# A change to a kernel

A Trainium2 kernel in raw Bass. Each change is traced through the code before it is run; then its result is given, and at the end why.

## The inputs

The reference program's inputs, by name, type and shape:

~~~text
x: float32 [2, 1024, 256]
ctx_1024: float32 [2, 77, 256]
L0_attn_Wq: float32 [256, 1024]
L0_attn_Wk: float32 [256, 1024]
L0_attn_Wv: float32 [256, 1024]
L0_attn_Wo: float32 [1024, 256]
L0_attn_W_feat: float32 [64, 128]
L0_xattn_Wq: float32 [256, 256]
L0_xattn_Wk: float32 [256, 256]
L0_xattn_Wv: float32 [256, 256]
L0_xattn_lambda_q1: float32 [8]
L0_xattn_lambda_q2: float32 [8]
L0_xattn_lambda_k1: float32 [8]
L0_xattn_lambda_k2: float32 [8]
L0_ffn_gate_w: float32 [16, 256]
L0_ffn_e_bias: float32 [16]
L0_ffn_gate_proj: float32 [16, 128, 256]
L0_ffn_up_proj: float32 [16, 128, 256]
L0_ffn_down_proj: float32 [16, 256, 128]
L0_ffn_shared_gate_w: float32 [128, 256]
L0_ffn_shared_up_w: float32 [128, 256]
L0_ffn_shared_down_w: float32 [256, 128]
~~~

## The kernel

This version passes the check below. Parts that the changes do not touch are left out, as marked.

~~~python
import itertools
from collections import deque
from contextlib import ExitStack
from functools import partial
import numpy as np
import concourse.bass as bass
from concourse import mybir
ALU = mybir.AluOpType
ACT = mybir.ActivationFunctionType
AX = mybir.AxisListType
F32 = mybir.dt.float32
F16 = mybir.dt.float16
I32 = mybir.dt.int32
U8 = mybir.dt.uint8
P = 128
B, S, D = 2, 1024, 256
CTX = 77
H, HD, NF = 16, 64, 128
PAIRS = H // 2
XHALVES, XD = 32, 8
XV = 16
NE, INTER, NGROUP, PER_GROUP, TOPK_GROUP, TOPK = 16, 128, 4, 4, 2, 4
SCALING = 2.5
LN_EPS = 1e-5
EPS = 1e-6 * NF
LAMBDA_INIT = 0.8
W_SCALE = 64.0
TB = 512
NT = TB // P
NBLK = B * S // TB
BLK_PER_BATCH = S // TB
KD = D // P
V1 = HD + 1
GH = 4
NG = XHALVES // GH
GN = GH * CTX
GC = 3
CHUNKS = NG * GC
RING = 2 * GC
LAG = 4
STAGED = 3
MAX_SCALE = 64.0
GV = GH * (XV + 1)
EXPERTS = NE + 1
GU = 2 * D
FW = GU + D
ROOT_STEPS = 12
DENSE = NBLK - 1
GROUPS = ((0, 1, 2),)
NGRP = len(GROUPS)
GROUP_OF = {b: g for g, blocks in enumerate(GROUPS) for b in blocks}
TOKENS = [len(blocks) * TB for blocks in GROUPS]
REGION = [t + P for t in TOKENS]
TILES = [2 * -(-(t * TOPK // P + NE - 1) // 2) for t in TOKENS]
PAIRS_OF = [t // 2 for t in TILES]
FIRST_BLOCKS = GROUPS[0][:-1]
LOADED = 16
ROUND = 1.5 * 2 ** 23
EARLY = (len(FIRST_BLOCKS) * TB * TOPK - NE * (P - 1)) // P // LOADED * LOADED
TABLES = ((0, EARLY), (EARLY, TILES[0]))
SPARE = [t - n * TOPK // P for t, n in zip(TILES, TOKENS)]
ROWS = [NE * r + s * P for r, s in zip(REGION, SPARE)]
TILE_BASE = [sum(TILES[:g]) for g in range(NGRP)]
PAIR_BASE = [sum(PAIRS_OF[:g]) for g in range(NGRP)]
PER_E, PER_R = 4, 2
RW = D + 2 * NE
NOWHERE = TOPK * max(TOKENS)
NOWHERES = NE + max(SPARE)
XG, YB, YG = 8, 3, 3
DR = 3
WROW = 64
COLS = 64
PIECE = 512
UP, DOWN = 2, 4
def weighs(b, last_chunk):
    return [("weigh", b, m) for g in range(NG) if last_chunk == GC * g + GC - 1 for m in (2 * g, 2 * g + 1)]
ATT = dict(project=(-2.194, -1.194), turn_keys=(1.648, 2.648), q_features=0.8, k_features=0.9, attend=(1.6999, 2.6999),
           state=(2.7, 3.7), output=(3.7, 4.7), turn_output=5.629, values_0=-0.391, values_1=0.185)
CHAIN = dict(first=3.86, first_d=0.011, out=4.03, out_d=0.204, norm1=4.79, turn=5.51, queries=5.52, scores=6.373,
             scores_d=0.068, maxima=9.38, probs=9.86, probs_d=0.164, norm2=14.298, cross=15.35, gate=15.7,
             route0=16.61, up=17.419, route1=16.75, route2=19.495, down=18.22, route3=21.62, prefix=22.36,
             dispatch=23.98, keep=25.463, table=27.507, dispatch_d=0.3)
CHAIN_2 = dict(first=3.234, first_d=0.034, out=4.173, out_d=0.158, norm1=4.657, turn=5.662, queries=6.036,
               scores=6.832, scores_d=0.067, maxima=9.097, probs=9.702, probs_d=0.134, norm2=14.199, cross=14.914,
               gate=16.543, route0=16.553, up=17.799, route1=17.339, route2=19.33, down=19.539, route3=19.34,
               prefix=19.709, dispatch=20.949, keep=20.959, table=20.969, dispatch_d=0.025)
HOLD = dict(values=0.285, project=0.65, turn_keys=0.342, q_features=0.754, state=0.5, attend=0.427, turn_output=0.51,
            k_features=0.49, output=0.486, project_out=0.237, turn_stream=0.182, queries=0.86, scores=0.5,
            turn_maxima=0.309, probs=0.564, weigh=0.5, turn_cross=0.5, gate=0.494, shared_up=0.23, shared_down=0.612,
            prefix=1.23, pack=0.49, weights=1.416, tile_turn=0.958, tile_up=0.454, tile_down=0.297, dense_gate=0.408,
            dense_up=0.411, dense_weigh=0.86)
MISC = dict(clear_d=0.6, values=0.6, values_d=0.05, split=-0.8, split_d=0.2, context=0.5, keys=4.126, tail=8.0, setup=-0.661, setup_d=1.0, load_x=2.087, split_x=-5.327, load_stream=12.607,
            experts_0=-7.44, experts_1=0.934, rows_in=-2.436, up=1.92, down=3.6)
def schedule():
    jobs = []
    def put(when, kind, b, n):
        jobs.append((when, len(jobs), (kind, b, n)))
    for n in range(0, 2 * NT, 2):
        put(-9, "values", 0, n)
    put(-9, "project", 0, 0)
    put(-9, "project", 0, 1)
    for c in range(NT):
        put(MISC["values"] + c * MISC["values_d"], "values", 0, 2 * c + 1)
    for i in range(6):
        put(MISC["split"] + i * MISC["split_d"], "split", 0, 7 + i)
    put(MISC["context"], "context", 0, 0)
    last = H * NBLK + 4
    for b in range(NBLK):
        for n in range(H):
            t = H * b + n
            pair = t - n % 2
            if t >= 2:
                put(pair + ATT["project"][n % 2], "project", b, n)
            for kind in ("turn keys", "state", "attend"):
                put(pair + ATT[kind.replace(" ", "_")][n % 2], kind, b, n)
            if n % 2 == 0:
                put(t + ATT["q_features"], "q features", b, n)
                put(t + ATT["k_features"], "k features", b, n)
            put(pair + ATT["output"][n % 2], "output", b, n)
        for n in range(PAIRS):
            put(H * b + 2 * n + ATT["turn_output"], "turn output", b, n)
        if b:
            for c in range(NT):
                put(H * b - NT + c + ATT["values_0"], "values", b, 2 * c)
                put(H * b + NT - 1 + c + ATT["values_1"], "values", b, 2 * c + 1)
            put(H * b + MISC["split_x"], "split x", b, 0)
        if b + 1 < NBLK:
            put(H * b + MISC["load_x"], "load x", b + 1, 0)
        put(H * b + MISC["load_stream"], "load stream", b, 0)
        if b % BLK_PER_BATCH == 0:
            put(H * b + 1.97 + H, "load context", b, 0)
        if b != DENSE:
            chain_jobs(put, H * (b + 1), b, CHAIN if b + 1 < DENSE else CHAIN_2)
    for n in range(NE * len(GROUPS[0]) + SPARE[0]):
        put(H + 2.98 + n * MISC["clear_d"], "clear", 0, n)
    for t in range(EXPERTS + 1):
        put(MISC["setup"] + t * MISC["setup_d"], "setup", 0, t)
    put(H * NBLK + MISC["experts_0"], "experts", 0, 0)
    put(H * NBLK + MISC["experts_1"], "experts", 0, 1)
    put(H * NBLK + MISC["keys"], "load keys", DENSE, 0)
    end_jobs(put, H * NBLK + MISC["tail"])
    for c in range(NT):
        put(4 * H * NBLK, "total", DENSE, c)
    put(4 * H * NBLK, "norm3", DENSE, 0)
    return [(when, job) for when, _, job in sorted(jobs)]
def chain_jobs(put, start, b, at):
    for n in range(NT):
        if n % 2 == 0:
            put(start + at["first"] + n // 2 * at["first_d"], "project first", b, n // 2)
        put(start + at["out"] + n * at["out_d"], "project out", b, n)
    put(start + at["norm1"], "norm1", b, 0)
    for n in range(2):
        put(start + at["turn"], "turn stream", b, n)
    for n in range(KD):
        put(start + at["queries"], "queries", b, n)
    for n in range(NT * NG):
        put(start + at["scores"] + (n // 4 * 4 + 3 if b == DENSE else n) * at["scores_d"], "scores", b, n)
    put(start + at["maxima"], "turn maxima", b, 0)
    for n in range(CHUNKS + LAG):
        when = start + at["probs"] + n * at["probs_d"]
        if n < CHUNKS:
            put(when, "probs", b, n)
        if n >= LAG:
            for _, _, m in weighs(b, n - LAG):
                put(when, "weigh", b, m)
    put(start + at["norm2"], "norm2", b, 0)
    for n in range(2):
        put(start + at["cross"], "turn cross", b, n)
        put(start + at["up"], "shared up", b, n)
        put(start + at["down"], "shared down", b, n)
    put(start + at["gate"], "gate", b, 0)
    for n in range(4):
        put(start + at[f"route{n}"], "route", b, n)
    if b == DENSE:
        put(start + at["weights"], "weights", b, 0)
    else:
        put(start + at["prefix"], "prefix", b, 0)
        for n in range(NT * TOPK):
            put(start + at["dispatch"] + n * at["dispatch_d"], "dispatch", b, n)
        put(start + at["keep"], "keep", b, 0)
        if b == FIRST_BLOCKS[-1]:
            put(start + at["prefix"], "table", 0, 0)
            put(start + at["prefix"] + 2, "pack", 0, 0)
        if b == GROUPS[GROUP_OF[b]][-1]:
            put(start + at["table"], "table", 0, 1)
END = dict(first=-4.321, first_d=0.2, out=-3.608, out_d=0.617, norm1=-0.273, turn=-0.263, queries=-0.064,
           scores=-0.054, scores_d=0.211, maxima=7.925, probs=9.352, probs_d=0.226, norm2=17.932, cross=19.565,
           gate=20.582, route0=20.715, up=21.293, route1=20.908, route2=21.704, down=22.55, route3=21.714,
           weights=23.547, dense=23.612, dense_d=2.121, dense_2=1.322, pick=0.895, keep=2.005, sum=5.091, sums=37.0,
           sums_d=1.0, sums_n=0.402, early=-3.421, early_d=1.1, late=5.6, late_d=1.05, pack=0.0)
def tile_time(k):
    early = EARLY // 2
    return END["early"] + k * END["early_d"] if k < early else END["late"] + (k - early) * END["late_d"]
def end_jobs(put_at, at):
    def put(when, kind, b, n):
        put_at(at + when, kind, b, n)
    for k in range(PAIRS_OF[0]):
        when, pace = tile_time(k), END["early_d"] if k < EARLY // 2 else END["late_d"]
        put(when + MISC["rows_in"], "rows in", 0, k)
        put(when, "tile turn", 0, k)
        put(when + MISC["up"] * pace, "tile up", 0, k)
        put(when + MISC["up"] * pace, "tile keep", 0, k)
        put(when + MISC["down"] * pace, "tile down", 0, k)
    put(END["pack"], "pack", 0, 1)
    chain_jobs(put, 0, DENSE, END)
    when = END["dense"]
    for e in range(NE):
        put(when, "dense gate", DENSE, e)
        put(when, "dense up", DENSE, e)
        put(when + END["pick"], "dense weigh", DENSE, e)
        put(when + END["keep"], "dense keep", DENSE, e)
        put(when + END["sum"], "dense down", DENSE, e)
        when += END["dense_d"] if when < tile_time(PAIRS_OF[0] - 1) + 1 + MISC["down"] else END["dense_2"]
    first = [(bb, c) for bb in GROUPS[0] for c in range(NT)]
    for i, (bb, c) in enumerate(first):
        put(END["sums"] + i * END["sums_d"], "fetch", bb, c)
        put(END["sums"] + (i + 2) * END["sums_d"], "combine", bb, c)
        if c == NT - 1:
            put(END["sums"] + (i + 2) * END["sums_d"] + END["sums_n"], "norm3", bb, 0)
CHAIN_KINDS = ("project_first", "project_out", "norm1", "turn_stream", "queries", "scores", "turn_maxima", "probs",
               "weigh", "norm2", "turn_cross", "gate", "shared_up", "shared_down", "route")
def job_bank(kind, b, n):
    if kind == "weigh":
        return (kind, b, n // 2)
    if kind == "project first":
        return ("project out", b, n)
    if kind == "project out":
        return (kind, b, n // 2)
    return (kind, b, n)
ON_PSUM = ("values", "project", "turn keys", "q features", "state", "attend", "turn output", "k features", "output",
           "project first", "project out", "turn stream", "queries", "scores", "turn maxima", "probs", "weigh", "turn cross", "gate",
           "shared up", "shared down", "prefix", "pack", "weights", "tile turn", "tile up", "tile down", "dense gate",
           "dense up", "dense weigh")
KEY_BANK, VALUE_BANK = 6, 7
FIRST_BANKS = NT
TOTAL_BANKS = (6, 7)
def allot(timed):
    bank_at = {}
    kept = (KEY_BANK, VALUE_BANK)
    open_sums = []
    free_at = [-H + 0.001 * i for i in range(8)]
    for i, (when, (kind, b, n)) in enumerate(timed):
        if kind == "q features" and (b, n) == (0, 4):
            kept = ()
        if (kind, b) == ("shared down", DENSE):
            kept = TOTAL_BANKS
            bank_at[kind, b, n] = TOTAL_BANKS[n]
        elif kind in ON_PSUM:
            keys = [job_bank(kind, b, n)]
            if kind in ("q features", "k features"):
                keys.append((kind, b, n + 1))
            for key in keys:
                if key not in bank_at:
                    bank_at[key] = min((i for i in range(8) if i not in kept and i not in open_sums),
                                       key=lambda i: free_at[i])
                free_at[bank_at[key]] = when + HOLD[key[0].replace(" ", "_")] + 0.00001 * i
            if kind == "project first":
                open_sums.append(bank_at[key])
            if kind == "project out" and n % 2 == 1:
                open_sums.remove(bank_at[key])
    return bank_at
LATER = dict(
    sync={},
    gpsimd={},
    scalar={},
    vector={},
    tensor={})
def engine_order(timed, engine):
    later = LATER[engine]
    def when(i):
        at, (kind, b, n) = timed[i]
        name = kind.replace(" ", "_")
        if b == DENSE and name in CHAIN_KINDS:
            name += "_last"
        return at + later.get(name, 0.0), i
    return [timed[i][1] for i in sorted(range(len(timed)), key=when)]
class Signal:
    def __init__(self, sem, per, unit, base=0):
        self.sem, self.per, self.unit, self.base = sem, per, unit, base
    def after(self, base, per):
        return Signal(self.sem, per, self.unit, base)
    def __call__(self, block, n):
        return self.sem, self.base + (block * self.per + n) * self.unit
def decoder_layer(nc, x, xT, ctxT, wq, wk, wv, wo, wfeat, xwqT, xwkT, xwvT, lam_q1, lam_q2, lam_k1,
                  lam_k2, gate_wT, e_bias, ffn_w, out):
    with ExitStack() as stack:
        def sb(name, shape, dt=F32):
            return stack.enter_context(nc.sbuf_tensor(name, shape, dt))
        def signal(name, per=1, unit=1):
            return Signal(stack.enter_context(nc.semaphore(name)), per, unit)
        TIMED = schedule()
        ORDER = {engine: engine_order(TIMED, engine) for engine in LATER}
        LATE = set(ORDER["scalar"][ORDER["scalar"].index(("gate", DENSE, 0)) + 1:])
        w_qkv = sb("w_qkv", [P, 3 * 2 * KD * H * HD], F16)
        WN = 2 * KD * H * HD
        w_q, w_k, w_v = (w_qkv[:, WN * i:WN * (i + 1)].rearrange("p (a k c) -> p a k c", a=2, k=KD) for i in range(3))
        w_o = sb("w_o", [P, 2, PAIRS, D], F16)
        w_xq = sb("w_xq", [P, 2, KD, D], F16)
        w_gate = sb("w_gate", [P, 2, KD, NE], F16)
# ... lines 300 to 313 left out
        pack_r = sb("pack_r", [P, max(TILES) // PER_R])
        pick = sb("pick", [WROW + NE, NE], F16)
        shift = sb("shift", [P, NT])
        start_i = sb("start_i", [P, NGRP, NE], I32)
# ... lines 318 to 340 left out
        def carve(mem, pos, cols):
            pos[0] += cols
            return mem[:, pos[0] - cols:pos[0]]
# ... lines 344 to 347 left out
        att = carve(attn_mem, at, 3 * NT * P).rearrange("p (r c t) -> p r c t", r=3, c=NT)
        state = sb("state", [P, H, V1])
        run = sb("run", [P, 2, NT - 1, V1])
        den = sb("den", [P, 2, NT, 1])
# ... lines 352 to 416 left out
        TE, TR = sum(TILES) // PER_E, sum(TILES) // PER_R
# ... lines 418 to 435 left out
        VEXT = XV * (XV + 1)
# ... lines 437 to 441 left out
        own_row = sb("own_row", [P, GH, 1])
        kb_last = state[:, :, :].rearrange("p h v -> p (h v)")[:, 0:KD * GN].bitcast(F16).rearrange("p (n a c) -> p n a c", n=KD,
                                                                                                  a=2)
        e_high = w_qkv[:, 0:NE * GU].rearrange("p (e c) -> p e c", e=NE)
# ... lines 446 to 450 left out
        at = [0]
        xg = carve(attn_mem, at, XG * 2 * RW).rearrange("p (r j c) -> p r j c", r=XG, j=2)
        xgT = carve(attn_mem, at, 3 * 2 * KD * P).bitcast(F16).rearrange("p (r a t) -> p r a t", r=3, a=2)
        hid = carve(attn_mem, at, 3 * 2 * P).rearrange("p (r t) -> p r t", r=3)
        hidT = carve(attn_mem, at, 3 * 2 * P).bitcast(F16).rearrange("p (r a t) -> p r a t", r=3, a=2)
# ... lines 456 to 462 left out
        wT = xv[0:WROW + NE, :, :, :].rearrange("p g c v -> p (g c v)").bitcast(F16)[:, 0:TB]
        sums = [yT_stage[:, 1024 * r:1024 * r + 1024].rearrange("p (t d) -> p t d", t=NT) for r in range(2)]
        banks = [stack.enter_context(nc.psum_tensor(f"ps{i}", [P, 512], F32)) for i in range(8)]
        BANK = allot(TIMED)
        def bank_of(kind, b, n):
            return banks[BANK[job_bank(kind, b, n)]]
        high_rows = (slice(0, HD), slice(HD, P))
        def stream_cols(j):
            return slice(2 * P * j, 2 * P * (j + 1))
        kb_scr = nc.dram_tensor("kb_blocks", [P, KD, 2, GN], F16, kind="Internal").ap()
        up_scr = nc.dram_tensor("up_split", [2, P, NE, GU], F16, kind="Internal").ap()
        down_scr = nc.dram_tensor("down_split", [2, P, NE, D], F16, kind="Internal").ap()
        xk_scr = nc.dram_tensor("xk_blocks", [B, 96, NG, GN], F16, kind="Internal").ap()
        xv_scr = nc.dram_tensor("xv_blocks", [B, P, NG, GC, GV], F32, kind="Internal").ap()
        sum_scr = nc.dram_tensor("sums", [NBLK, P, NT, D], F32, kind="Internal").ap()
        rows_in = [nc.dram_tensor(f"rows_in{g}", [ROWS[g], RW], F32, kind="Internal").ap() for g in range(NGRP)]
        rows_out = [nc.dram_tensor(f"rows_out{g}", [NOWHERE + NOWHERES * P, D], F32, kind="Internal").ap() for g in range(NGRP)]
# ... lines 480 to 546 left out
        for half in range(2):
# ... lines 548 to 554 left out
            if half == 0:
                FEAT_PIECE = len(pieces)
                pieces.append((None, None, None, full_stage[:, 0:NF]))
        FIRST_V, FIRST_Q, FIRST_K, LAST_V, LAST_Q, LAST_K = 1, 3, 5, 8, 10, 12
        QKV_PIECES = len(pieces) - 1
# ... lines 560 to 567 left out
        LATE_PIECES = len(pieces) - QKV_PIECES - 1
        w_loaded = [signal(f"loaded{n}", 1, 16) for n in range(len(pieces))]
        yg_loaded = [w_loaded[XG + r].after(16, 1) for r in range(YG)]
        xg_loaded = [w_loaded[r].after(32 if r == FEAT_PIECE else 16, 2) for r in range(XG)]
        def piece_stage(n):
            like, mem = pieces[n][1], pieces[n][3]
            return mem.rearrange("p (k n) -> p k n", k=like.shape[1]) if len(like.shape) == 3 else mem
        def value_turn(b, n):
            return NT * (n % 2) + n // 2 + 1
        def split_to(e):
            return sh_w[:, :, :] if e == 0 else fs_out[:, e % 2, :, :]
        def loaded(engine, table, most):
            _, values = nc.values_load_multi_w_load_instructions(
                table, engines=[engine], min_val=0, max_val=most,
                skip_runtime_bounds_check_because="counts of tokens bound the row, a minimum bounds the expert")
            return values
        def pair_id(grp, k):
            return PAIR_BASE[grp] + k
        CONSTS = 14 + NGRP + 11 + PER_E + PER_R + 2
        block = stack.enter_context(nc.Block())
        @block.sync
        def _(sp):
            def load_piece(n):
                if n == FEAT_PIECE:
                    for parity in range(2):
                        rows = slice(HD * parity, HD * parity + HD)
                        sp.dma_start(pieces[n][3][rows, :], wfeat).then_inc(w_loaded[n].sem, 16)
                else:
                    sp.dma_start(piece_stage(n), pieces[n][0]).then_inc(w_loaded[n].sem, 16)
            key_parts, value_parts = [], []
            for b in range(B):
                for m in range(KD):
                    for part, row in ((0, 0), (0, 32), (1, 64)):
                        for q in range(4):
                            key_parts.append((xk_scr[b, row:row + 32, 4 * m + q, :],
                                              kb_hl[32 * q:32 * q + 32, KD * b + m, part, :]))
                for j in range(GH):
# ... lines 605 to 614 left out
            n_ctx = len(ctx_parts)
            def load_context(b):
                sp.dma_start(xk[0:96, :, 0:GN], xk_scr[b]).then_inc(xkv_placed.sem, 16)
                sp.dma_start(xv[:, :, :, :], xv_scr[b]).then_inc(xkv_placed.sem, 16)
            def setup(e):
                if e < EXPERTS:
                    if e >= 2:
# ... lines 622 to 643 left out
                if e == EXPERTS:
                    sp.wait_ge(*ctx_stored(0, n_ctx))
                    sp.wait_ge(*xk_const(0, NG))
                    load_context(0)
            for k in range(KD):
                sp.dma_start(x_stage[:, k, :], xT[:, k, 0:TB]).then_inc(xs_first[k].sem, 16)
# ... lines 650 to 660 left out
            for b in range(B):
                sp.dma_start(xv_scr[b], xv[:, :, :, :]).then_inc(zero_stored.sem, 16)
            for n, keys in ((QKV_PIECES + 1, FIRST_K), (QKV_PIECES + 2, LAST_K)):
                sp.wait_ge(*w_high(0, keys + 1))
                sp.wait_ge(*w_low(0, keys + 1))
                load_piece(n)
            for kind, b, n in ORDER["sync"]:
                if kind == "setup":
                    setup(n)
                elif kind == "clear":
                    if n == 0:
# ... lines 672 to 675 left out
                    else:
                        i, skip = len(GROUPS[0]) - 1, n - NE * len(GROUPS[0]) + 1
                        first, size = NE * REGION[0] + P * (skip - 1), P
                    sp.dma_start(rows_in[0][first:first + size, :].rearrange("(k p) d -> p k d", p=P),
                                 zero_row[:, skip:skip + RW].unsqueeze(1).to_broadcast([P, size // P, RW])
                                 ).then_inc(cleared[i].sem, 16)
                elif kind == "load x":
# ... lines 683 to 685 left out
                    else:
                        sp.wait_ge(*x_high(b - 1, 1))
                        sp.wait_ge(*x_low(b - 1, 1))
                    sp.dma_start(x_stage[:, :, :], xT[:, :, bass.ts(b, TB)]).then_inc(xs_loaded.sem, 16)
                elif kind == "load stream":
                    if b >= 2:
                        sp.wait_ge(*scattered[b - 2](0, NT * TOPK))
                        sp.wait_ge(*summed(b - 2, 2))
                    sp.dma_start(stream[:, b % 2, :, :], x[:, b, :, :]).then_inc(xin_loaded.sem, 16)
                elif kind == "load context":
                    if b + BLK_PER_BATCH < NBLK + 1 and b > 0:
                        sp.wait_ge(*weighed(b - 1, 2 * NG))
                        load_context(b // BLK_PER_BATCH)
                elif kind == "queries" and n == KD - 1:
                    sp.wait_ge(*xq_high(b, KD))
                    for part, row in ((0, 0), (1, 32)):
                        if part:
                            sp.wait_ge(*xq_low(b, KD))
                        for q in range(4):
                            sp.dma_start(xq[row:row + 32, q:NG:4, :], xq_hl[32 * q:32 * q + 32, part, :, :]
                                         ).then_inc(xq_placed.sem, 16)
                elif kind == "keep" and b < NBLK - 1:
                    sp.wait_ge(*summed(b, 2))
                    sp.dma_start(sum_scr[b], acc[:, :, :]).then_inc(sum_stored.sem, 16)
                elif kind == "load keys":
                    sp.wait_ge(*o_done(NBLK - 1, H))
                    sp.wait_ge(*run_ready(NBLK - 1, H))
                    sp.dma_start(kb_last, kb_scr).then_inc(xkv_placed.sem, 16)
                elif kind == "experts":
                    if n == 0:
                        sp.wait_ge(*v_done(NBLK - 1, 2 * NT))
                        sp.wait_ge(*fs_stored[0](0, (EXPERTS - 1) // 2 * 2))
                        sp.wait_ge(*fs_stored[1](0, (EXPERTS - 1) // 2 * 2))
                        sp.dma_start(d_high, down_scr[0]).then_inc(e_loaded.sem, 16)
                    else:
                        sp.wait_ge(*p_done(NBLK - 1, H))
                        sp.dma_start(e_high, up_scr[0]).then_inc(e_loaded.sem, 16)
                        sp.dma_start(d_low, down_scr[1]).then_inc(e_loaded.sem, 16)
                        sp.wait_ge(*kf_done(NBLK - 1, PAIRS))
                        sp.dma_start(e_low, up_scr[1]).then_inc(e_loaded.sem, 16)
                elif kind == "rows in":
                    i = pair_id(b, n)
                    if n == 0:
                        for bb in FIRST_BLOCKS:
                            sp.wait_ge(*scattered[bb](0, NT * TOPK))
                    if 2 * n == EARLY:
                        sp.wait_ge(*scattered[GROUPS[b][-1]](0, NT * TOPK))
                        sp.wait_ge(*cleared[-1](0, NE + SPARE[b]))
                    if i == 0:
                        sp.wait_ge(*o_done(NBLK - 1, H))
                        sp.wait_ge(*run_ready(NBLK - 1, H))
                    if i >= XG:
                        sp.wait_ge(*t_kept(0, i - XG + 1))
                    if 2 * n in (0, EARLY):
                        sp.wait_ge(*table_ready(0, 1 if n == 0 else 2))
                    if 2 * n % LOADED == 0:
                        t = (TILE_BASE[b] + 2 * n) // PER_R
                        rows_of = loaded(mybir.EngineType.SP, row_i[0:1, t:t + LOADED // PER_R], 256 ** PER_R - 1)
                    for j in range(2):
                        m = (2 * n + j) % LOADED
                        row = nc.s_assert_within(rows_of[m // PER_R] // 256 ** (m % PER_R) % 256 * P, 0, ROWS[b] - P,
                                                 skip_runtime_bounds_check_because="counts of tokens bound the row")
                        sp.dma_start(xg[:, i % XG, j, :], rows_in[b][bass.ds(row, P), :]
                                     ).then_inc(xg_loaded[i % XG].sem, 16)
                elif kind == "fetch":
                    i = NT * b + n
                    blocks = GROUPS[GROUP_OF[b]]
                    if (b, n) == (blocks[0], 0):
                        pairs = PAIR_BASE[GROUP_OF[b]] + len(range(PAIRS_OF[GROUP_OF[b]]))
                        for r in range(YB):
                            sp.wait_ge(*yb_sent[r](len(range(r, pairs, YB)), 0))
                    if i >= YG:
                        sp.wait_ge(*folded(0, i - YG + 1))
                    first = TOPK * (TB * blocks.index(b) + P * n)
                    sp.dma_start(yg[i % YG], rows_out[GROUP_OF[b]][first:first + TOPK * P, :].rearrange(
                        "(p k) d -> p k d", k=TOPK)).then_inc(yg_loaded[i % YG].sem, 16)
                    if n == 0 and b < NBLK - 1:
                        if b >= 2:
                            sp.wait_ge(*out_stored[b % 2](0, b // 2))
                        sp.wait_ge(*sum_stored(b, 1))
                        sp.dma_start(sums[b % 2], sum_scr[b]).then_inc(sum_loaded[b % 2].sem, 16)
                elif kind == "norm3":
                    sp.wait_ge(*normed[2](b, NT))
                    done = acc[:, :, :] if b == NBLK - 1 else sums[b % 2]
                    sp.dma_start(out[:, b, :, :], done).then_inc(out_stored[b % 2].sem, 16)
            for r in range(2):
                sp.wait_ge(*out_stored[r](0, NBLK // 2))
        @block.gpsimd
        def _(pool):
            pool.memset(ident[:, :], 0.0).then_inc(consts.sem, 1)
            pool.memset(causal[:, :, :], 1.0).then_inc(consts.sem, 1)
            pool.memset(carry[:, :, :], 1.0).then_inc(consts.sem, 1)
            pool.memset(before_g[:, :, :], 1.0).then_inc(consts.sem, 1)
            pool.memset(own_half[:, :], 1.0).then_inc(consts.sem, 1)
            pool.memset(tri[:, :], 1.0).then_inc(consts.sem, 1)
            pool.memset(ones[:, :], 1.0).then_inc(consts.sem, 1)
            pool.iota(count_i[:, :], [[1, TOPK]], base=1, channel_multiplier=0).then_inc(consts.sem, 1)
            pool.iota(tile_i[:, :], [[1, 1]], base=0, channel_multiplier=1).then_inc(consts.sem, 1)
            pool.memset(pack_e[:, :], 0.0).then_inc(consts.sem, 1)
            pool.memset(pack_r[:, :], 0.0).then_inc(consts.sem, 1)
            pool.memset(pick[:, :], 0.0).then_inc(consts.sem, 1)
            for g in range(NGRP):
                pool.iota(start_i[:, g, :], [[REGION[g], NE]], base=0, channel_multiplier=0).then_inc(consts.sem, 1)
# ... lines 789 to 827 left out
            for first in (0, WROW):
                pool.wait_ge(consts.sem, done)
                pool.affine_select(out=pick[:, :], in_=pick[:, :], compare_op=ALU.not_equal, fill=1.0, base=-first,
                                   pattern=[[-1, NE]], channel_multiplier=1).then_inc(consts.sem, 1)
                done += 1
            def key_blocks(m):
                part = xk[:, 2 * m:2 * m + 2, :]
                pool.memset(part, 0.0).then_inc(xk_const.sem, 1)
                pool.wait_ge(*xk_const(0, 2 * m + 1))
                own = part[:, :, 0:GN].rearrange("p g (j n) -> p g j n", j=GH)
                pool.affine_select(out=own, in_=own, compare_op=ALU.not_equal, fill=-MAX_SCALE,
                                   base=-96 - 2 * m * GH, pattern=[[-GH, 2], [-1, GH], [0, CTX]],
                                   channel_multiplier=1).then_inc(xk_const.sem, 1)
            for kind, b, n in ORDER["gpsimd"]:
                if kind == "setup" and 4 <= n < 4 + NG // 2:
                    key_blocks(n - 4)
                elif kind == "project":
                    pool.wait_ge(*p_sq(b, n + 1))
                    parts = qk[:, n % 2, n // 2 % 2, :, :]
                    pool.tensor_tensor(parts[:, 3, :], square[:, n % 2, :], parts[:, 2, :],
                                       ALU.subtract).then_inc(p_sql.sem, 1)
                elif kind == "weigh" and n % 2 == 1:
                    g = n // 2
                    pool.wait_ge(*xo_kept(b, g + 1))
# ... lines 852 to 855 left out
                    pool.tensor_tensor(stream[:, b % 2, :, cols], stream[:, b % 2, :, cols],
                                       xsum[:, g % 2, :, :].rearrange("p (c h) d -> p c (h d)", c=NT),
                                       ALU.add).then_inc(xo_added.sem, 1)
                elif kind == "dispatch":
                    if n == 0:
                        pool.wait_ge(*slots_ready(b, 1))
                        i = GROUPS[0].index(b)
                        pool.wait_ge(*cleared[i](0, NE if i + 1 < len(GROUPS[0]) else NE + SPARE[0]))
                    pool.indirect_dma_start(
                        rows_in[GROUP_OF[b]], bass.IndirectOffsetOnAxis(ap=slot_i[:, b, n:n + 1], axis=0),
                        row_mem[:, b % 2, n // TOPK, :], None).then_inc(scattered[b].sem, 16)
                elif kind == "tile down":
                    i = pair_id(b, n)
                    pool.wait_ge(*t_kept(0, i + 1))
                    for j in range(2):
                        pool.indirect_dma_start(
                            rows_out[b], bass.IndirectOffsetOnAxis(ap=dest[:, i % YB, j:j + 1], axis=0),
                            yb[:, i % YB, j, :], None).then_inc(yb_sent[i % YB].sem, 16)
                elif kind == "combine":
                    i = NT * b + n
                    four = yg[i % YG]
# ... lines 877 to 879 left out
                    pool.tensor_tensor(four[:, 0, :], four[:, 0, :], four[:, 1, :], ALU.add).then_inc(paired.sem, 1)
                elif kind == "dense keep":
                    pool.wait_ge(*dn_high(0, n + 1))
                    pool.tensor_tensor(dense_hT[:, n % DR, 1, :], dense_h[:, n % DR, :], dense_hT[:, n % DR, 0, :],
                                       ALU.subtract).then_inc(dn_low.sem, 1)
        @block.scalar
        def _(act):
            def keep_values(b, n):
                act.wait_ge(*v_done(b, value_turn(b, n)))
                if b:
                    act.wait_ge(*o_done(b - 1, H // 2 * (n % 2 + 1)))
                act.activation(v1[:, n // 2, H // 2 * (n % 2):H // 2 * (n % 2 + 1), 0:HD],
                               bank_of("values", b, n)[:, :].rearrange("p (h d) -> p h d", d=HD), ACT.Copy,
                               scale=1 / W_SCALE).then_inc(v_kept.sem, 1)
            def split_piece(n):
                if n == FEAT_PIECE:
                    act.wait_ge(*w_loaded[n](0, 2))
                    act.activation(w_feat_high[:, :], pieces[n][3], ACT.Copy).then_inc(w_high.sem, 1)
                else:
                    act.wait_ge(*w_loaded[n](0, 1))
                    act.activation(pieces[n][1], piece_stage(n), ACT.Copy, scale=W_SCALE).then_inc(w_high.sem, 1)
            def setup(s):
                if 1 <= s < 1 + LATE_PIECES:
                    split_piece(QKV_PIECES + s)
# ... lines 904 to 922 left out
            for kind, b, n in ORDER["scalar"]:
                bank = bank_of(kind, b, n) if kind in ON_PSUM else None
                if kind == "values" and (b or n % 2):
                    keep_values(b, n)
                elif kind == "split":
                    split_piece(n)
                elif kind == "setup":
                    setup(n)
                elif kind == "project":
                    act.wait_ge(*p_done(b, n + 1))
                    parts = qk[:, n % 2, n // 2 % 2, :, :]
# ... lines 934 to 939 left out
                    act.activation(parts[:, 2, :], square[:, n % 2, :], ACT.Copy).then_inc(p_sq.sem, 1)
                elif kind == "turn keys":
                    act.wait_ge(*turned_k(b, n + 1))
                    act.activation(kt[:, n % 2, :, :].rearrange("p c f -> p (c f)"), bank[:, :],
# ... lines 944 to 948 left out
                elif kind == "k features":
                    act.wait_ge(*kf_done(b, n // 2 + 1))
                    for m in (n, n + 1):
                        act.activation(kf[m % 4], bank_of(kind, b, m)[:, :], ACT.Exp).then_inc(kf_exp.sem, 1)
                elif kind == "turn output":
                    act.wait_ge(*yt_done(b, n + 1))
                    if b:
                        act.wait_ge(*wo_done(b - 1, NT // 2))
                    act.activation(yT[:, 0, n, :], bank[:, :], ACT.Copy).then_inc(yt_high.sem, 1)
                elif kind == "turn stream":
                    act.wait_ge(*x1_turned(b, n + 1))
                    if (b, n) == (0, 0):
# ... lines 961 to 1003 left out
                elif kind == "tile turn":
                    i = pair_id(b, n)
                    act.wait_ge(*t_turned(0, i + 1))
                    if i >= 3:
                        act.wait_ge(*t_up(0, i - 2))
                    act.activation(xgT[:, i % 3, 0, :], bank[:, :], ACT.Copy).then_inc(t_high.sem, 1)
                elif kind == "tile up":
                    i = pair_id(b, n)
# ... lines 1012 to 1063 left out
        def _(dve):
# ... lines 1065 to 1068 left out
            dve.memset(xv[:, :, :, :], 0.0).then_inc(zeros_v.sem, 1)
            def split_x(b):
                dve.wait_ge(*xs_loaded(b, 1))
                if b >= 2:
                    dve.wait_ge(*v_done(b - 2, 2 * NT))
                    dve.wait_ge(*p_done(b - 2, H))
                dve.tensor_copy(x_split[:, b % 2, 0, :, :], x_stage[:, :, :]).then_inc(x_high.sem, 1)
                dve.wait_ge(*x_high(b, 1))
                dve.tensor_tensor(x_split[:, b % 2, 1, :, :], x_stage[:, :, :], x_split[:, b % 2, 0, :, :],
                                  ALU.subtract).then_inc(x_low.sem, 1)
            def split_low(n):
                _, high, low, _ = pieces[n]
                dve.wait_ge(*w_high(0, n + 1))
                dve.scalar_tensor_tensor(low, piece_stage(n), W_SCALE, high, ALU.mult,
                                         ALU.subtract).then_inc(w_low.sem, 1)
            def setup(s):
                if s == 0:
                    for b in range(B):
# ... lines 1087 to 1142 left out
            def mark(ins):
                steps[0] += 1
                ins.then_inc(dve_step.sem, 1)
                return steps[0]
            def step_done(step):
                dve.wait_ge(*dve_step(0, step))
            def marked():
                dve.wait_ge(*dve_step(0, steps[0]))
            def link(ins):
                mark(ins)
                marked()
            def denominators(b, n):
                o = bank_of("output", b, n)[:, 0:NT * V1].rearrange("p (c v) -> p c v", v=V1)
                dve.wait_ge(*o_done(b, n + 1))
                return mark(dve.tensor_scalar(den[:, n % 2, :, :], o[:, :, HD:V1], EPS, None, ALU.add))
            def reciprocals(n, den_at):
                step_done(den_at)
                return mark(dve.reciprocal(rec[:, n % 2, :, :], den[:, n % 2, :, :]))
            def attended(b, n, rec_at):
                o = bank_of("output", b, n)[:, 0:NT * V1].rearrange("p (c v) -> p c v", v=V1)
                step_done(rec_at)
                dve.tensor_tensor(y[:, n // 2 % 2, :, HD * (n % 2):HD * (n % 2) + HD], o[:, :, 0:HD],
                                  rec[:, n % 2, :, :].to_broadcast([P, NT, HD]), ALU.mult).then_inc(o_kept.sem, 1)
# ... lines 1166 to 1191 left out
            def totals(c):
                return banks[TOTAL_BANKS[c // 2]][:, D * (c % 2):D * (c % 2) + D]
            def statistics(c, data):
                link(dve.bn_stats(st[:, c, :], data))
                mark(dve.bn_aggr(mv[:, c, :], st[:, c, :]))
            def inverse_root(times=1.0):
                v, a, r = root_v[:, :, 0], root_a[:, :, 0], rstd[:, :, 0]
                link(dve.tensor_scalar(v, mv[:, :, 1], LN_EPS * times ** 2, None, ALU.add))
                link(dve.tensor_scalar(r.bitcast(I32), v.bitcast(I32), -0.5, float(0x5F3759DF), ALU.mult, ALU.add))
                link(dve.tensor_tensor(a, r, r, ALU.mult))
                link(dve.scalar_tensor_tensor(a, a, -0.5 * 0.375, v, ALU.mult, ALU.mult))
                link(dve.scalar_tensor_tensor(r, a, 1.5 * 0.375, r, ALU.add, ALU.mult))
                link(dve.tensor_tensor(a, r, r, ALU.mult))
                link(dve.scalar_tensor_tensor(a, a, 64 / 9, v, ALU.mult, ALU.mult))
                link(dve.scalar_tensor_tensor(a, a, -10 / 3, a, ALU.add, ALU.mult))
                link(dve.scalar_tensor_tensor(r, a, 5.0, r, ALU.add, ALU.mult))
            def normalize(which, b, data):
                marked()
                inverse_root()
                for c in range(NT):
                    dve.tensor_scalar(data[:, c, :], data[:, c, :], mv[:, c, 0:1], rstd[:, c, :], ALU.subtract,
                                      ALU.mult).then_inc(normed[which].sem, 1)
            f = "p t e -> p (t e)"
            def ranks(v, gt, eq, before, n, rank):
                other = v.unsqueeze(2).to_broadcast([P, NT, n, n])
                own = v.unsqueeze(3).to_broadcast([P, NT, n, n])
                mark(dve.tensor_tensor(gt, other, own, ALU.is_gt))
                link(dve.tensor_tensor(eq, other, own, ALU.is_equal))
                link(dve.tensor_tensor(eq, eq, before.unsqueeze(1).to_broadcast([P, NT, n, n]), ALU.mult))
                link(dve.tensor_tensor(gt, gt, eq, ALU.add))
                link(dve.tensor_reduce(rank, gt.rearrange("p t i j -> p (t i) j"), AX.X, ALU.add))
# ... lines 1223 to 1281 left out
            def slots(b):
# ... lines 1283 to 1287 left out
                link(dve.tensor_tensor(place[:, :, :], bank[:, 0:NT * NE].rearrange("p (t e) -> p t e", t=NT),
                                       row.unsqueeze(1).to_broadcast([P, NT, NE]), ALU.add))
                dve.tensor_tensor(row, row, bank[:, NT * NE:NT * NE + NE], ALU.add).then_inc(px_kept.sem, 1)
                link(dve.tensor_tensor(one_hot, e_rank[:, :, :].unsqueeze(2).to_broadcast(wide),
                                       count[:, 0:TOPK].unsqueeze(1).unsqueeze(3).to_broadcast(wide), ALU.is_equal))
                link(dve.tensor_tensor(picked, one_hot, place[:, :, :].unsqueeze(2).to_broadcast(wide), ALU.mult))
                link(dve.tensor_reduce(slot_f[:, :], picked.rearrange("p c k e -> p (c k) e"), AX.X, ALU.add))
                dve.tensor_copy(slot_i[:, b, :], slot_f[:, :]).then_inc(slots_ready.sem, 1)
            def table(part):
                row = filled[:, 0, :]
                offset = -(P - 1) / 2 if part == 0 else (P - 1) / 2
# ... lines 1299 to 1525 left out
        def _(pe):
            expert_of = {}
            unaddressed = deque()
            def byte_of(b, n, j, width):
                return pe.snap(expert_of[b, n, j] * (2 * width))
            def up_weights(b, n, j, part, k, a):
                first = 2 * (D * k + P * part)
                return e_bytes[a][:, bass.ds(byte_of(b, n, j, GU) + first, 2 * P)].bitcast(F16)
            def down_weights(b, n, j, a):
                return d_bytes[a][:, bass.ds(byte_of(b, n, j, D), 2 * D)].bitcast(F16)
            def address_ahead():
                if unaddressed:
                    pe.lower_ap(unaddressed.popleft()(), for_matmul_weights=True)
            def three_pass(dst, lhs, rhs, first=True, last=True, ahead=True):
                for n, (i, j) in enumerate(((0, 0), (0, 1), (1, 0))):
                    ins = pe.matmul(dst, lhs(i), rhs(j), start=first and n == 0, stop=last and n == 2)
                    if ahead:
                        address_ahead()
                return ins
            def by_columns(dst, lhs, rhs, start, stop):
                for at in range(0, P, COLS):
                    ins = pe.matmul(dst[at:at + COLS, :], lhs[:, at:at + COLS], rhs, start=start, stop=stop)
                return ins
# ... lines 1549 to 1570 left out
            for kind, b, n in ORDER["tensor"]:
# ... lines 1572 to 1831 left out
                elif kind == "tile turn":
                    i = pair_id(b, n)
                    pe.wait_ge(*xg_loaded[i % XG](i // XG + 1, 0))
                    if 2 * n in (0, EARLY):
                        pe.wait_ge(*table_ready(0, 1 if n == 0 else 2))
# ... lines 1837 to 1917 left out
def kernel(x, ctx_1024, L0_attn_Wq, L0_attn_Wk, L0_attn_Wv, L0_attn_Wo, L0_attn_W_feat, L0_xattn_Wq, L0_xattn_Wk,
# ... lines 1919 to 1922 left out
    from concourse.bass_utils import run_bass_kernel_spmd
    def with_shared(shared, experts):
        return np.concatenate([np.asarray(shared)[None], np.asarray(experts)], 0)
    def by_rows(w):
        w = np.swapaxes(w, -1, -2)
        return w.reshape(EXPERTS, KD, P, INTER).transpose(0, 2, 1, 3)
    gate = by_rows(with_shared(L0_ffn_shared_gate_w, L0_ffn_gate_proj))
    up = by_rows(with_shared(L0_ffn_shared_up_w, L0_ffn_up_proj))
    gate_up = np.concatenate([gate, up], -1).reshape(EXPERTS, P, GU)
    down = np.swapaxes(with_shared(L0_ffn_shared_down_w, L0_ffn_down_proj), 1, 2)
    def in_turn(rows):
        rows = np.array(rows).reshape(B * S // (2 * P), 2, 2, P // 2, D)
        rows[:, 1] = rows[:, 1, ::-1].copy()
        return rows
# ... lines 1937 to 1950 left out
    args = {name: nc.dram_tensor(name, a.shape, mybir.dt.from_np(a.dtype), kind="ExternalInput").ap()
            for name, a in arrays.items()}
    args["out"] = nc.dram_tensor("out", (P, NBLK, NT, D), F32, kind="ExternalOutput").ap()
# ... lines 1954 to 1957 left out
~~~

## The check

Each version is built for the chip and then run in the instruction-level simulator with its race detector on. The run must end, and the outputs must be finite and agree with the reference within bounds. A version can fail by a data race, a semaphore race, a deadlock, NaN or inf, wrong values, a read of memory that it has not written, or a refusal by the build. The simulator fills memory that was never written with NaN and refuses most reads of bytes that still belong to an earlier tile.

## Change 1, to the kernel above

~~~diff
--- before.py
+++ after.py
@@ -746,6 +746,8 @@
                         row = nc.s_assert_within(rows_of[m // PER_R] // 256 ** (m % PER_R) % 256 * P, 0, ROWS[b] - P,
                                                  skip_runtime_bounds_check_because="counts of tokens bound the row")
                         sp.dma_start(xg[:, i % XG, j, :], rows_in[b][bass.ds(row, P), :]
+                                     ).then_inc(xg_loaded[i % XG].sem, 16)
+                        sp.dma_start_transpose(xgT[:, i % 3, 0, :].rearrange("p (q t) -> p q t", q=4), rows_in[b].bitcast(F16)[bass.ds(row, P), 0:2 * D]
                                      ).then_inc(xg_loaded[i % XG].sem, 16)
                 elif kind == "fetch":
                     i = NT * b + n
~~~

### Trace

1. The diff has one hunk, in the sync engine's "rows in" branch, inside `for j in range(2)`.
   - The existing load of `xg[:, i % XG, j, :]` and its `.then_inc(xg_loaded[i % XG].sem, 16)` stay as they were.
   - A new `sp.dma_start_transpose` writes `xgT[:, i % 3, 0, :]`, viewed with q=4. It reads `rows_in[b].bitcast(F16)[bass.ds(row, P), 0:2 * D]` and adds another 16 to the same semaphore.

2. Shapes.
   - `xgT` is carved as 3*2*KD*P = 1536 fp32 columns, so 3072 F16 columns. With r=3 and a=2, t is 512.
   - The destination is therefore [128, 4, 128] F16, 1024 bytes per partition.
   - RW = 256 + 32 = 288 fp32, so the F16 view has 576 columns and `0:2 * D` takes 512 of them. The source is [128, 512] F16, which transposes into four 128 by 128 blocks. The element counts agree.

3. Is the operation legal for its queue?
   - The Trainium skill's DMA page allows the transpose from SP, to SBUF, for 2-byte types, with partitions a multiple of 16 and 32-byte alignment.
   - SP, F16 and 128 partitions fit. Slot starts are 2048 bytes apart per partition. The carve offset ahead of `xgT` is XG*2*RW = 4608 fp32 = 18432 bytes, a multiple of 32, if the base of `attn_mem` is aligned.
   - Whether the builder takes the register-held row is not shown, so a refusal stays possible but has no printed support.

4. Is the destination indexed by `j`? It is not: `xgT[:, i % 3, 0, :]` depends only on `i`.
   - For i=0, j=0, a transpose writes `xgT[:, 0, 0, :]`, all 1024 bytes.
   - For i=0, j=1, a second transpose with another `row` writes the same 1024 bytes.
   - Between them SP issues only the plain load of `xg[:, 0, 1, :]`. No `sp.wait_ge` stands inside the `j` loop.
   - Does one queue order the two writes? The Trainium skill's DMA page says that two DMAs on the same engine or queue are not ordered in their writes, and that only the completion semaphore orders them. No wait on `xg_loaded` follows on SP. Two unordered writes reach the same SBUF bytes at the first pair, on every schedule.

5. Who else touches these bytes?
   - ScalarE writes them in "tile turn": `act.activation(xgT[:, i % 3, 0, :], bank[:, :], ACT.Copy).then_inc(t_high.sem, 1)`, after `t_turned(0, i + 1)` and, for i >= 3, after `t_up(0, i - 2)`.
   - The sync side has only `if i >= XG: sp.wait_ge(*t_kept(0, i - XG + 1))`, with XG = 8, while `xgT` has three slots.
   - Middle trip i=3: SP writes slot 0 without waiting for `t_up` of pair 0. Pairs 0 to 3 can all be issued with no consumer wait, so the transpose of pair 3 lands in slot 0 unordered with ScalarE's write for pair 0.
   - At i=8 SP waits for `t_kept(0, 1)`, which does not cover pair 5. The slot written is 2, last used by pair 5. Still unordered.
   - The race therefore continues on later trips.

6. Semaphore counts.
   - `xg_loaded[r]` is `w_loaded[r].after(16, 2)`, unit 16 and base 16 (32 for the feature piece).
   - PE's wait `xg_loaded[i % XG](i // XG + 1, 0)` asks at i=0 for 16 + 1*2*16 = 48.
   - Before the change exactly two DMAs supplied the 32 above the base. Now four supply 64, reaching 80, so any two of them, or partial counts of all four, meet 48.
   - PE may then read `xg[:, 0, 1, :]` before its load has landed, and the wait no longer names its increments. For i=8 the wait is for 80, which pair 0 alone already supplies.
   - This is a real second fault: a semaphore race, with a data race on `xg` behind it.

7. Could the values be right anyway? The transposed F16 halves of fp32 words are not the high part that ScalarE stores. A transpose landing after that write would corrupt the stationary or moving data. This is schedule-dependent and later than step 4.

8. Two transposing streams: the printed lines show transposes on SP only, so the crossbar rule on different streams is not met by them. Reads of `rows_in` repeat the plain load's rows behind the same `scattered` waits, so the source adds no fault.

9. Weighing. The pair of transposes in step 4 conflicts at the first trip, before PE can reach its weakened wait, and no semaphore on any schedule orders them. The conflict with ScalarE in step 5 supports the same class. The semaphore fault of step 6 is the nearest rival, since the race detector could judge the wait first; a refusal of the dynamic transpose is less likely. The forecast is a failure, first as a data race on `xgT`.

Verdict before the run: it fails with a data race (chance of passing: 2 in 100).

### Result

The version produced NaN or inf.

~~~text
NonfiniteError: rows_in0 has 989 nan elements, 1.50909423828125%
~~~

## Trying a fix

The message rejects data of `rows_in0`: 989 NaN elements at 1.50909423828125% make 65536, exactly the [128, 512] source of one added transpose. `rows_in[b]` holds F32; `.bitcast(F16)` reads each word as two halves. A low half is arbitrary mantissa bits; its five exponent bits are all ones about once in 32, so about one half in 64 is NaN, near the count. The added source expression sets it off. A repair can move raw bits as a 2-byte integer. Behind this stand steps 4 to 6: `j` must choose the half of `xgT`, the slot must be free, and PE's wait must count four DMAs. With SP waiting for `t_up`, "rows in" can follow "tile up" of pair i - 3, since otherwise pair 5 precedes the "queries" job on SP and can hold it up. Overlaid attention bytes likely need `yt_done`.

~~~diff
--- before.py
+++ after.py
@@ -91,5 +91,5 @@
             dense_up=0.411, dense_weigh=0.86)
 MISC = dict(clear_d=0.6, values=0.6, values_d=0.05, split=-0.8, split_d=0.2, context=0.5, keys=4.126, tail=8.0, setup=-0.661, setup_d=1.0, load_x=2.087, split_x=-5.327, load_stream=12.607,
-            experts_0=-7.44, experts_1=0.934, rows_in=-2.436, up=1.92, down=3.6)
+            experts_0=-7.44, experts_1=0.934, rows_in=-1.1, up=1.92, down=3.6)
 def schedule():
     jobs = []
@@ -569,5 +569,5 @@
         w_loaded = [signal(f"loaded{n}", 1, 16) for n in range(len(pieces))]
         yg_loaded = [w_loaded[XG + r].after(16, 1) for r in range(YG)]
-        xg_loaded = [w_loaded[r].after(32 if r == FEAT_PIECE else 16, 2) for r in range(XG)]
+        xg_loaded = [w_loaded[r].after(32 if r == FEAT_PIECE else 16, 4) for r in range(XG)]
         def piece_stage(n):
             like, mem = pieces[n][1], pieces[n][3]
@@ -737,4 +737,8 @@
                     if i >= XG:
                         sp.wait_ge(*t_kept(0, i - XG + 1))
+                    if i == 0:
+                        sp.wait_ge(*yt_done(NBLK - 1, PAIRS))
+                    if i >= 3:
+                        sp.wait_ge(*t_up(0, i - 2))
                     if 2 * n in (0, EARLY):
                         sp.wait_ge(*table_ready(0, 1 if n == 0 else 2))
@@ -748,5 +752,5 @@
                         sp.dma_start(xg[:, i % XG, j, :], rows_in[b][bass.ds(row, P), :]
                                      ).then_inc(xg_loaded[i % XG].sem, 16)
-                        sp.dma_start_transpose(xgT[:, i % 3, 0, :].rearrange("p (q t) -> p q t", q=4), rows_in[b].bitcast(F16)[bass.ds(row, P), 0:2 * D]
+                        sp.dma_start_transpose(xgT[:, i % 3, j, :].bitcast(mybir.dt.uint16).rearrange("p (q t) -> p q t", q=4), rows_in[b].bitcast(mybir.dt.uint16)[bass.ds(row, P), 0:2 * D]
                                      ).then_inc(xg_loaded[i % XG].sem, 16)
                 elif kind == "fetch":
~~~

Integer halves cannot be NaN. The two transposes get separate halves, wait for the slot's last reader, and are counted by PE's wait, so the later writes of both halves follow them. The slot time -1.1 puts each "rows in" just after "tile up" of pair i - 3, which should avoid deadlock. Risks: a builder that refuses uint16 transposes, a left-out wait that uses the old count, a left-out reader of the overlaid bytes, and a left-out write of the low half. Chance of passing: 66 in 100.

The patched version passed the check.

The run confirms that integer halves pass and that the four-DMA count, the slot waits and the later "rows in" hold together; none was tested alone, nor the patched version on a chip. The integer view moves the same bytes, so against the message it only quiets the finite test; the other edits mend steps 4 to 6. Both transposes stay, but ScalarE overwrites half 0. That half 0 goes unread before that, that half 1 is rewritten, and the `yt_done` wait, rest on left-out lines. Plain loads lose their eight-slot lead; the `t_up` wait could stand after them.

## Why change 1 failed

The rule is a finite test on a DMA's operand as it is typed. It comes from the message and is borne out by the run in which the same rows pass as integers. Before the change the shown load of these rows read them as F32, in which type they are likely ordinary finite floats. The transpose only reorders 2-byte elements, so nothing printed makes those patterns harmful to its own move on a chip; to this message only the checker objects.

The trace in hindsight. Step 8 went wrong: "Reads of `rows_in` repeat the plain load's rows behind the same `scattered` waits, so the source adds no fault." It checked ordering and took the same bytes to be the same values. Step 3 accepted "F16" as a legal type, and step 7 named "the transposed F16 halves of fp32 words" but asked only whether the result was right, not whether a lower half is finite.

Step 9 ranked the pair of transposes first and forecast a data race, which the run did not report. That overlap needs the second one (j=1), while the first (j=0) already reads such halves, so the test likely fires there.

The faults of steps 4, 5 and 6 stand on the code, though no run shows them. The patched version mends all three: `j` picks the half, SP waits for `t_up`, and the wait at pair 0 asks for 80, which needs all four DMAs from base 16.

To carry over. When an added DMA views fp32 data as a 16-bit float, ask what the lower halves look like in that type: in F16, arbitrary bits have an all-ones exponent about once in 32, and a checker that tests operands for finiteness can stop there, before any race that needs a second transfer.
